# A change to a kernel

A Trainium2 kernel in raw Bass. Each change is traced through the code before it is run; then its result is given, and at the end why.

## The inputs

From the reference program:

~~~python
kernel_name = 'mk_adaln_ffn_d2_seqx_r8_a4fa26'
~~~

The reference program's inputs, by name, type and shape:

~~~text
x: float32 [4, 256, 128]
cond_1024: float32 [4, 128]
L0_cond_w_q: float32 [128, 128]
L0_cond_b_q: float32 [128]
L0_cond_w_k: float32 [128, 128]
L0_cond_b_k: float32 [128]
L0_cond_w_v: float32 [128, 128]
L0_cond_b_v: float32 [128]
L0_cond_w_o: float32 [128, 128]
L0_cond_b_o: float32 [128]
L0_cond_w_f1: float32 [128, 512]
L0_cond_b_f1: float32 [512]
L0_cond_w_f2: float32 [512, 128]
L0_cond_b_f2: float32 [128]
L0_cond_w_ada: float32 [128, 768]
L0_cond_b_ada: float32 [768]
L0_ffn_gate_w: float32 [64, 128]
L0_ffn_gate_bias: float32 [64]
L0_ffn_We_gate: float32 [64, 128, 64]
L0_ffn_We_up: float32 [64, 128, 64]
L0_ffn_We_down: float32 [64, 64, 128]
L0_ffn_Ws_gate: float32 [128, 64]
L0_ffn_Ws_up: float32 [128, 64]
L0_ffn_Ws_down: float32 [64, 128]
L1_cond_base_up: float32 [128, 128]
L1_cond_base_down: float32 [128, 128]
L1_cond_ln_gamma: float32 [128]
L1_cond_ln_beta: float32 [128]
L1_cond_W1: float32 [128, 128]
L1_cond_bias1: float32 [128]
L1_cond_W2: float32 [128, 4096]
L1_cond_bias2: float32 [4096]
L1_ffn_w_gate: float32 [384, 128]
L1_ffn_w_up: float32 [384, 128]
L1_ffn_w_down: float32 [128, 384]
~~~

## The kernel

This version passes the check below. Parts that the changes do not touch are left out, as marked.

~~~python
import math
from contextlib import ExitStack
import numpy as np
import concourse.bass as bass
from concourse import mybir
F32 = mybir.dt.float32
F32R = mybir.dt.float32r
I32 = mybir.dt.int32
ALU = mybir.AluOpType
ACT = mybir.ActivationFunctionType
X = mybir.AxisListType.X
EPS = 1e-7
# ... lines 13 to 20 left out
BIG = 1e30
def program(nc, a, out, cw_dram):
    x_d = a["x"].rearrange("b s d -> (b s) d")
    B, S, D = a["x"].shape
    TOK = B * S
    P = 128
    NT = TOK // P
# ... lines 28 to 30 left out
    FF = a["L0_cond_w_f1"].shape[1]
    KF = FF // P
    NE = a["L0_ffn_gate_w"].shape[0]
    NG = 8
    EG = NE // NG
# ... lines 36 to 41 left out
    HALF = 512
    PAIRS = NE // 2
    RING = 4
    WS = 4
    LAG = 3
    AHEAD = 2
    ctx = ExitStack()
    with ctx:
# ... lines 50 to 52 left out
        def sem(name):
            if name not in sems:
                sems[name] = ctx.enter_context(nc.semaphore(name))
            return sems[name]
        PS = ctx.enter_context(nc.psum_tensor("PS", [P, 8, HALF], F32))
        ident = sb("ident", [P, P])
# ... lines 59 to 70 left out
        w_f1 = sb("w_f1", [P, FF])
        b_f1 = sb("b_f1", [P, FF])
        w_f2 = sb("w_f2", [P, KF, D])
        b_f2 = sb("b_f2", [P, D])
        gate_w = sb("gate_w", [NE, D])
        gate_wT = sb("gate_wT", [P, NE])
        gate_b = sb("gate_b", [P, NE])
        ws_gate = sb("ws_gate", [P, 64])
        ws_up = sb("ws_up", [P, 64])
# ... lines 80 to 84 left out
        bias1 = sb("bias1", [P, 1])
# ... lines 86 to 89 left out
        q_w = sb("q_w", [P, 9, P])
        q_wT = sb("q_wT", [P, 9, P])
# ... lines 92 to 95 left out
        uT = sb("uT", [P, TOK])
        xT = sb("xT", [P, TOK])
        SQ = sb("SQ", [P, 3 * NT * D])
        qkv = sb("qkv", [P, 3, NT, D])
        BIG1 = sb("BIG1", [P, 2, NT * NH * 4 * HD])
        BIG2 = sb("BIG2", [P, NT * NH * 32])
        pexp = sb("pexp", [P, 4, 2 * HALF])
# ... lines 103 to 112 left out
        f1 = BIG1[:, 0, :].rearrange("p (t n) -> p t n", t=NT)
        f1T = BIG1[:, 1, :].rearrange("p (k n) -> p k n", k=KF)
        ringw = BIG1[:, 0, 0:RING * 3 * P].rearrange("p (s k n) -> p s k n", s=RING, k=3)
        ringc = BIG1[:, 1, :].rearrange("p (s n) -> p s n", s=RING)
        sil = SQ[:, 0:2 * HALF].rearrange("p (s n) -> p s n", s=2)
        tb = SQ[:, 2 * HALF:4 * HALF].rearrange("p (s n) -> p s n", s=2)
        hb = SQ[:, 4 * HALF:6 * HALF].rearrange("p (s n) -> p s n", s=2)
        hsplit = qkT[:, :, :, :, :].rearrange("p a b g n -> p (a b g n)")\
            .rearrange("p (s c n) -> p s c n", s=4, c=2)
        hTs = sb("hTs", [P, 2, TOK], F32R)
        wsplit = sb("wsplit", [P, WS, 3, 2, P], F32R)
# ... lines 124 to 129 stand in the diff
        cT = sb("cT", [P, B])
        hcT = sb("hcT", [P, B])
        nhf = nh[:, :, :].rearrange("p a n -> p (a n)")
        low = nhf[:, 0:HALF].rearrange("p (k b r) -> p k b r", k=4, b=B)
        lowT = nhf[:, HALF:2 * HALF].rearrange("p (k n) -> p k n", k=4)
        oaf = o_acc[:, :, :, :].rearrange("p t h c -> p (t h c)")
        down_e = oaf[:, 0:HALF].rearrange("p (b n) -> p b n", b=B)
        up_e = oaf[:, HALF:2 * HALF].rearrange("p (b n) -> p b n", b=B)
        gateF = BIG1[:, 0, 0:MI * TOK].rearrange("p (m n) -> p m n", m=MI)
        upF = BIG1[:, 1, 0:MI * TOK].rearrange("p (m n) -> p m n", m=MI)
        sgF = SQ[:, :].rearrange("p (m n) -> p m n", m=MI)
        g2F = qkv[:, :, :, :].rearrange("p a t d -> p a (t d)")
# ... lines 142 to 162 left out
        def pair_weights(sp, j, e0):
            for k, name in ((0, "L0_ffn_We_gate"), (1, "L0_ffn_We_up")):
                sp.dma_start(ringw[:, j, k, :].rearrange("p (e f) -> p e f", e=2),
                             a[name][bass.ds(e0, 2)].rearrange("e h f -> h e f")).then_inc(sem(f"w_loaded{j}"), 16)
            sp.dma_start(ringw[:, j, 2, :],
                         a["L0_ffn_We_down"][bass.ds(e0, 2)].rearrange("e f h -> (e f) h"))\
                .then_inc(sem(f"w_loaded{j}"), 16)
# ... lines 170 to 175 left out
        def _(sp):
# ... lines 177 to 186 left out
            for i, k in enumerate("qkv"):
# ... lines 188 to 190 left out
            sp.dma_start(bias1[:, :], a["L1_cond_bias1"].rearrange("(n a) -> n a", a=1),
# ... lines 192 to 196 left out
            load(q_w[:, 0:3, :], a["L1_ffn_w_up"].rearrange("(m p) i -> p m i", p=P), "ld_qw")
            load(q_w[:, 3:6, :], a["L1_ffn_w_gate"].rearrange("(m p) i -> p m i", p=P), "ld_qw")
            load(q_w[:, 6:9, :], a["L1_ffn_w_down"].rearrange("p (m i) -> p m i", m=3), "ld_qw")
            load(w_o[:, :], a["L0_cond_w_o"], "ld_o")
            load(b_o[:, :], row("L0_cond_b_o").to_broadcast([P, D]), "ld_o")
            load(w_f1[:, :], a["L0_cond_w_f1"], "ld_f1")
            load(b_f1[:, :], row("L0_cond_b_f1").to_broadcast([P, FF]), "ld_f1")
            load(w_f2[:, :, :], a["L0_cond_w_f2"].rearrange("(k p) n -> p k n", p=P), "ld_f2")
            load(b_f2[:, :], row("L0_cond_b_f2").to_broadcast([P, D]), "ld_f2")
            load(gate_b[:, :], row("L0_ffn_gate_bias").to_broadcast([P, NE]), "ld_gb")
            load(ws_gate[:, :], a["L0_ffn_Ws_gate"], "ld_sh")
            load(ws_up[:, :], a["L0_ffn_Ws_up"], "ld_sh")
            load(ws_down[:, :], a["L0_ffn_Ws_down"], "ld_sh")
            sp.wait_ge(sem("values_mm"), B * NH // 4)
            load(w2, a["L1_cond_W2"], "ld_w2")
            sp.wait_ge(sem("f2_mm"), 2)
            for j in range(RING):
                pair_weights(sp, j, 2 * j)
            sp.wait_ge(sem("cwT_ready"), 1)
            sp.dma_start(cw_dram, cwT[:, :]).then_inc(sem("cw_stored"), 16)
# ... lines 217 to 219 left out
            with sp.Fori(0, PAIRS // RING - 1) as it:
                for j in range(RING):
                    sp.wait_ge(sem("w_split"), RING * it + j + 1)
# ... lines 223 to 231 left out
        def _(pool):
            G = nc.gpsimd
            G.memset(ident[:, :], 0.0).then_inc(sem("pool_a"), 1)
# ... lines 235 to 238 left out
            G.affine_select(out=ident[:, :], in_=ident[:, :], compare_op=ALU.not_equal, fill=1.0, base=0,
# ... lines 240 to 248 left out
            for k in range(3):
                w = q_w[:, 3 * k:3 * k + 3, :].rearrange("p m (b c) -> p (m b) c", c=BLK)
                r = q_r[:, 12 * k:12 * k + 12].unsqueeze(2).to_broadcast([P, 12, BLK])
                s = q_s[:, 12 * k:12 * k + 12].unsqueeze(2).to_broadcast([P, 12, BLK])
                G.tensor_tensor(w, w, r, ALU.mult).then_inc(sem("wq_a"), 1)
                pool.wait_ge(sem("wq_a"), 3 * k + 1)
                G.tensor_scalar(w, w, ROUND, ROUND, ALU.add, ALU.subtract).then_inc(sem("wq_a"), 1)
                pool.wait_ge(sem("wq_a"), 3 * k + 2)
                G.tensor_tensor(w, w, s, ALU.mult).then_inc(sem("wq_a"), 1)
                pool.wait_ge(sem("wq_a"), 3 * k + 3)
            pool.wait_ge(sem("ar_ready"), 1)
            G.memset(low, 0.0).then_inc(sem("low_zero"), 1)
            def mixed(r, par, j, wait_slot=True):
# ... lines 262 to 264 left out
                G.tensor_tensor(hb[:, par, :], tb[:, par, :], ringc[:, j, par * HALF:(par + 1) * HALF], ALU.mult)\
                    .then_inc(sem("h_done"), 1)
            def expert_pair(it, j, peeled=False):
                pool.wait_ge(sem(f"mix_loaded{j}"), 32 * (it + 1))
                for par in range(2):
                    mixed(2 * (RING * it + j) + par, par, j, wait_slot=not (peeled and j == 0))
# ... lines 271 to 277 left out
        def _(pe):
            T = nc.tensor
# ... lines 280 to 282 left out
            for t in range(NT):
                m = T.transpose(PS[:, 6 + t // 4, (t % 4) * P:(t % 4 + 1) * P], xt[:, t, :], ident[:, :])
# ... lines 285 to 287 left out
            T.transpose(PS[:, 5, 0:B], cond[:, :], ident[0:B, 0:B]).then_inc(sem("condT_mm"), 1)
# ... lines 289 to 291 left out
            def modulation(b, c0, n, bank, col):
                T.matmul(PS[:, bank, col:col + n], condT[:, b:b + 1].to_broadcast([P, P]),
                         w_ada[:, c0:c0 + n], start=True, stop=False)
                return T.matmul(PS[:, bank, col:col + n], ones[0:1, :], b_ada[:, c0:c0 + n], start=False, stop=True)
# ... lines 296 to 300 left out
            T.transpose(PS[:, 5, 0:P], base_up[:, :], ident[:, :])
            T.transpose(PS[:, 5, P:P + NE], gate_w[:, :], ident[0:NE, 0:NE]).then_inc(sem("bup_mm"), 1)
            def transposed(src, ready, n, done):
                pe.wait_ge(sem(ready), n + 1)
                for t in range(4 * n, 4 * n + 4):
                    m = T.transpose(PS[:, n, (t % 4) * P:(t % 4 + 1) * P], src[:, t, :], ident[:, :])
                m.then_inc(sem(done), 1)
# ... lines 308 to 311 left out
            for t in range(NT):
# ... lines 313 to 316 left out
                T.matmul(PS[:, 2 + t % 2, 0:3 * D], uT[:, t * P:(t + 1) * P],
# ... lines 318 to 324 left out
            def qk_transposes(b):
                for i in range(TB):
                    for k, src in ((0, qs), (1, ks)):
# ... lines 328 to 331 left out
                        for g in range(4):
                            m = T.transpose(PS[:, 4, g * P:(g + 1) * P],
                                            src[:, b * TB + i, 4 * g:4 * g + 4, :, :]
                                            .rearrange("p h c d -> p (h c d)"), ident[:, :])
                        m.then_inc(sem("qkT_mm"), 1)
            NU = NH // 2
            def scores(n):
# ... lines 339 to 343 left out
                for kt in range(TB):
                    for j in range(2):
                        r0 = 32 * (2 * pr + j)
                        m = T.matmul(PS[:, 2 * (n % 2) + j, kt * S:(kt + 1) * S],
# ... lines 348 to 350 left out
            def values(grp):
# ... lines 352 to 356 left out
                for kt in range(TB):
                    for j in range(4):
                        m = T.matmul(PS[32 * j:32 * j + 32, 5 + grp % 2, 0:S],
# ... lines 360 to 363 left out
            def o_transposes(grp):
# ... lines 365 to 367 left out
                for i in range(TB):
                    m = T.transpose(PS[:, 7, (grp % 2) * S + i * P:(grp % 2) * S + (i + 1) * P],
                                    oT_sb[:, grp % 2, i * P:(i + 1) * P], ident[:, :])
# ... lines 371 to 387 left out
                transposed(u, "oh_ready", n, "ohT_mm")
            pe.wait_ge(sem("ld_o"), 32)
            for t in range(NT):
                if t % 4 == 0:
                    pe.wait_ge(sem("ohT_ready"), t // 4 + 1)
                m = T.matmul(PS[:, 2 + t // 4, (t % 4) * P:(t % 4 + 1) * P], uT[:, t * P:(t + 1) * P], w_o[:, :],
# ... lines 394 to 431 stand in the diff
                for r in range(R):
                    m = T.matmul(PS[:, 5, :].rearrange("p (k b r) -> p k b r", k=4, b=B)[:, k, :, r],
                                 w2v[:, k, :, r], hcT[:, :], start=True, stop=True)
            m.then_inc(sem("low_mm"), 1)
            pe.wait_ge(sem("low_ready"), 1)
            for k in range(4):
                m = T.transpose(PS[:, 6, k * P:(k + 1) * P], low[:, k, :, :].rearrange("p b r -> p (b r)"),
                                ident[:, :])
            m.then_inc(sem("lowT_mm"), 1)
            pe.wait_ge(sem("lowT_ready"), 1)
            for b in range(B):
                r0 = 32 * b
                T.matmul(PS[:, 4 + b, 0:P], lowT[r0:r0 + R, 2, :], lowT[r0:r0 + R, 3, :], start=True, stop=True)
# ... lines 445 to 455 stand in the diff
                if t % 4 == 0:
                    pe.wait_ge(sem("hT_ready"), t // 4 + 1)
# ... lines 458 to 472 stand in the diff
                                 skip_group_check=skip)
                return m
            def gate_up(q, par, j, first=False):
                x = hTs[:, :, par * HALF:(par + 1) * HALF]
                pe.wait_ge(sem("silu_done"), q - 1)
                three_pass(PS[:, par, :], wsplit[:, j, 0, :, :], x, P, True, True).then_inc(sem("gate_mm"), 1)
                pe.wait_ge(sem("t_done"), q - 1)
                three_pass(PS[:, 2 + par, :], wsplit[:, j, 1, :, :], x, P, True, True).then_inc(sem("up_mm"), 1)
            def down(q, slot, par, j, stop=False):
# ... lines 482 to 492 stand in the diff
                         skip_group_check=True).then_inc(sem("down_mm"), 1)
            pe.wait_ge(sem("hTs_ready"), 4)
            UNITS = 2 * PAIRS
            STEP = 8
            for r in range(LAG):
                if r % 2 == 0:
                    pe.wait_ge(sem("w_split"), r // 2 + 1)
                gate_up(r + 2, r % 2, r // 2 % WS)
            with pe.Fori(0, UNITS // STEP - 1) as it:
                for k in range(STEP):
                    if (k + LAG) % 2 == 0:
                        pe.wait_ge(sem("w_split"), STEP // 2 * it + (k + LAG) // 2 + 1)
                    gate_up(STEP * it + k + LAG + 2, (k + LAG) % 2, (k + LAG) // 2 % WS)
                    down(STEP * it + k + 2, k % 4, k % 2, k // 2 % WS)
            for k in range(STEP):
                r = UNITS - STEP + k
                if k + LAG < STEP:
                    if (k + LAG) % 2 == 0:
                        pe.wait_ge(sem("w_split"), (r + LAG) // 2 + 1)
# ... lines 512 to 514 left out
            for b in range(B):
                m = T.matmul(PS[:, b // 2, (b % 2) * S:(b % 2 + 1) * S], down_e[:, b, :], x1T[:, b * S:(b + 1) * S],
# ... lines 517 to 519 left out
            for b in range(B):
                if b % 2 == 0:
                    pe.wait_ge(sem("mid_ready"), b // 2 + 1)
                m = T.matmul(PS[:, 2 + b // 2, (b % 2) * S:(b % 2 + 1) * S], up_e[:, b, :],
# ... lines 524 to 526 left out
            for t in range(NT):
                m = T.transpose(PS[:, 4 + t // 4, (t % 4) * P:(t % 4 + 1) * P], x1T[:, t * P:(t + 1) * P], ident[:, :])
                if t % 4 == 3:
                    m.then_inc(sem("x1tok_mm"), 1)
            def spread_max(i):
                pe.wait_ge(sem("pmax_ready"), i + 1)
                T.matmul(PS[:, 7, (i % 4) * P:(i % 4 + 1) * P], gmx[:, i:i + 1].to_broadcast([P, P]), ident[:, :],
                         start=True, stop=True).then_inc(sem("max_mm"), 1)
            spread_max(0)
            for n in range(2 * MI):
# ... lines 537 to 540 left out
                T.matmul(PS[:, n, :], q_wT[:, 3 + n // 2, :], cq[:, n % 2 * HALF:(n % 2 + 1) * HALF],
                         start=True, stop=True).then_inc(sem("g_mm"), 1)
            for n in range(2 * MI):
                pe.wait_ge(sem("g_copied"), n + 1)
                T.matmul(PS[:, n, :], q_wT[:, n // 2, :], cq[:, n % 2 * HALF:(n % 2 + 1) * HALF],
# ... lines 546 to 550 left out
            for m in range(MI):
                pe.wait_ge(sem("oq_ready"), m + 1)
                for t in range(NT):
                    mm = T.matmul(PS[:, t // 4, (t % 4) * P:(t % 4 + 1) * P], gateF[:, m, t * P:(t + 1) * P],
                                  q_wT[:, 6 + m, :], start=(m == 0 and t % 4 == 0), stop=(m == MI - 1), skip_group_check=True)
# ... lines 556 to 558 left out
        def _(act):
            A = nc.scalar
            def copy_out(dst, bank, mm, value, done):
                act.wait_ge(sem(mm), value)
                A.activation(dst, PS[:, bank, :], ACT.Copy).then_inc(sem(done), 1)
            for n in range(2):
                copy_out(xT[:, n * HALF:(n + 1) * HALF], 6 + n, "xT_mm", n + 1, "xT_ready")
            act.wait_ge(sem("condT_mm"), 1)
            A.activation(condT[:, :], PS[:, 5, 0:B], ACT.Copy).then_inc(sem("condT_ready"), 1)
            act.wait_ge(sem("ld_x"), 16)
            A.activation(SQ[:, 0:TOK], flat(xt), ACT.Square).then_inc(sem("sqx_ready"), 1)
            act.wait_ge(sem("ada_mm"), 1)
            A.activation(ada[:, :, 0:2 * D], PS[:, 2:4, :].rearrange("p a (b n) -> p (a b) n", b=2), ACT.Copy)\
                .then_inc(sem("ada_ready"), 1)
            act.wait_ge(sem("bup_mm"), 1)
            A.activation(base_upT[:, :], PS[:, 5, 0:P], ACT.Copy).then_inc(sem("bup_ready"), 1)
            A.activation(gate_wT[:, :], PS[:, 5, P:P + NE], ACT.Copy).then_inc(sem("bup_ready"), 1)
# ... lines 576 to 581 stand in the diff
                act.wait_ge(sem(f"u{k + 1}_ready"), 2)
                A.activation(SQ[:, 0:TOK], flat(u), ACT.Square).then_inc(sem("squ_ready"), 1)
            norm_parts(0)
            for n in range(2):
                copy_out(uT[:, n * HALF:(n + 1) * HALF], n, "u1T_mm", n + 1, "u1T_ready")
            normed(0)
            for n in range(2):
                for k in range(3):
# ... lines 590 to 592 left out
                    A.activation(SQ[:, (k * NT + 4 * n) * D:(k * NT + 4 * n + 4) * D],
                                 qkv[:, k, 4 * n:4 * n + 4, :].rearrange("p t d -> p (t d)"), ACT.Square)\
                        .then_inc(sem("sqh_ready"), 1)
            for b in range(B):
                act.wait_ge(sem("ada2_mm"), b + 1)
                A.activation(ada[:, b, 2 * D:6 * D], PS[:, 4 + b, :], ACT.Copy).then_inc(sem("ada2_ready"), 1)
            for n in range(B * NH // 2):
                act.wait_ge(sem("scores_mm"), n + 1)
                if n >= 4:
                    act.wait_ge(sem("values_mm"), (n - 4) // 2 + 1)
                A.activation(pexp[:, n % 4, :], PS[:, 2 * (n % 2):2 * (n % 2) + 2, :].rearrange("p a n -> p (a n)"),
                             ACT.Exp, scale=1.0 / math.sqrt(HD)).then_inc(sem("exp_done"), 1)
            act.wait_ge(sem("on_ready"), 1)
            A.activation(SQ[:, 0:TOK], flat(ar), ACT.Square).then_inc(sem("sqo_ready"), 1)
            def projected(k):
                act.wait_ge(sem("ar_ready"), k + 1)
# ... lines 609 to 618 stand in the diff
            norm_parts(1)
            for n in range(2):
                copy_out(uT[:, n * HALF:(n + 1) * HALF], n, "u2T_mm", n + 1, "u2T_ready")
            normed(1)
            for t in range(NT):
                act.wait_ge(sem("f1T_mm"), t + 1)
                A.activation(f1T[:, :, t * P:(t + 1) * P], PS[:, t % 2, :].rearrange("p (k n) -> p k n", k=KF),
                             ACT.Copy).then_inc(sem("f1T_ready"), 1)
                if t == 0:
                    act.wait_ge(sem("nu_read"), 2)
                if t >= 2:
# ... lines 630 to 658 stand in the diff
            def high(r, par, slot, wait_slot=True):
                act.wait_ge(sem("h_done"), r + 1)
# ... lines 661 to 671 stand in the diff
                act.wait_ge(sem("t_done"), r + 1)
                silu(r + 2, par, P)
            def split_high(p, nj, turn, wait_slot=True):
                act.wait_ge(sem(f"w_loaded{nj}"), 48 * turn)
                if wait_slot:
                    act.wait_ge(sem("down_mm"), 2 * p)
                A.activation(wsplit[:, nj, :, 0, :], ringw[:, nj, :, :], ACT.Copy).then_inc(sem("w_high"), 1)
            def expert_units(it, first=False, last=False):
                for k in range(STEP):
# ... lines 681 to 684 left out
                    if k % 2 == 1 and not (last and j >= RING - AHEAD):
                        split_high(RING * it + j, (j + AHEAD) % RING, it + 1 + (j + AHEAD) // RING,
# ... lines 687 to 693 left out
            for n in range(2):
                act.wait_ge(sem("mid_mm"), n + 1)
                A.activation(midT[:, n * HALF:(n + 1) * HALF], PS[:, n, :], ACT.Gelu).then_inc(sem("mid_ready"), 1)
            for n in range(2):
                act.wait_ge(sem("x1tok_mm"), n + 1)
                A.activation(flat(x1tok)[:, n * HALF:(n + 1) * HALF], PS[:, 4 + n, :], ACT.Copy)\
                    .then_inc(sem("x1tok_ready"), 1)
            def rounded(dst, src, i):
                return A.activation(dst, src, ACT.Identity, bias=magic[:, 0:1], scale=qsc[:, i, 1:2])
            act.wait_ge(sem("qsc_ready"), 1)
            rounded(cq[:, HALF:TOK], cF[:, HALF:TOK], 0).then_inc(sem("cr_ready"), 1)
            for n in range(2 * MI):
                act.wait_ge(sem("g_mm"), n + 1)
                A.activation(gateF[:, n // 2, n % 2 * HALF:(n % 2 + 1) * HALF], PS[:, n, :], ACT.Copy)\
                    .then_inc(sem("g_copied"), 1)
            def up_copy(m):
                act.wait_ge(sem("u_mm"), 2 * m + 2)
                A.activation(upF[:, m, :], PS[:, 2 * m:2 * m + 2, :].rearrange("p a n -> p (a n)"), ACT.Copy)\
                    .then_inc(sem("u_copied"), 1)
            def sigmoid(m):
# ... lines 714 to 716 left out
                A.activation(sgF[:, m, :], gateF[:, m, :], ACT.Sigmoid, scale=qsc[:, 1, 2:3])\
                    .then_inc(sem("sig_ready"), 1)
            A.activation(sig_round[:, :], magic[:, :], ACT.Sigmoid).then_inc(sem("sig_table"), 1)
# ... lines 720 to 729 left out
            for m in range(MI):
                rounded(upF[:, m, :], upF[:, m, :], 2).then_inc(sem("ur_ready"), 1)
                act.wait_ge(sem("ur_ready"), m + 1)
                A.activation(upF[:, m, :], upF[:, m, :], ACT.Identity, bias=magic_neg[:, 0:1])\
# ... lines 734 to 737 left out
            act.wait_ge(sem("qsc_ready"), 5)
            for m in range(1, MI):
                rounded(sgF[:, m, :], sgF[:, m, :], 4).then_inc(sem("or_ready"), 1)
        @block.vector
        def _(dve):
            V = nc.vector
            steps = [0]
# ... lines 745 to 750 stand in the diff
                dve.wait_ge(sem(name), value)
            def rsqrt(y, s, t):
                step(V.tensor_scalar(y.bitcast(I32), s.bitcast(I32), -0.5, RSQRT_GUESS, ALU.mult, ALU.add))
                for _ in range(3):
                    step(V.tensor_tensor(t, y, y, ALU.mult))
                    step(V.scalar_tensor_tensor(t, t, -0.5, s, ALU.mult, ALU.mult))
# ... lines 757 to 761 left out
            def hyper_norm(k, src, shift, scale1):
# ... lines 763 to 765 left out
                tell(V.tensor_tensor(xc[:, :, :], src[:, :, :], over_d(s[:, 1, :]), ALU.subtract),
                     "xc_ready", k + 1)
                dve.wait_ge(sem("sqx_ready"), k + 1)
                step(V.tensor_reduce(s[:, 0, :], SQ[:, 0:TOK].rearrange("p (t d) -> p t d", t=NT), X, ALU.add))
# ... lines 770 to 784 left out
                step(V.tensor_reduce(s[:, 2, :], SQ[:, TOK:2 * TOK].rearrange("p (t d) -> p t d", t=NT), X, ALU.add))
                dve.wait_ge(sem("ln_ready"), k + 1)
                step(V.scalar_tensor_tensor(s[:, 10, :], s[:, 10, :], 0.5, s[:, 4, :], ALU.mult, ALU.mult))
                step(V.tensor_tensor(s[:, 12, :], s[:, 12, :], s[:, 10, :], ALU.subtract))
# ... lines 789 to 798 left out
                for n in range(2):
                    b = slice(2 * n, 2 * n + 2)
                    tell(V.tensor_tensor(by_batch(u)[:, b], by_batch(u)[:, b], ada_of(shift)[:, b], ALU.add),
                         f"u{k + 1}_ready", n + 1)
            def norm_clamp(k):
                dve.wait_ge(sem("squ_ready"), k + 1)
                tell(V.tensor_reduce(st[:, 15, :], SQ[:, 0:TOK].rearrange("p (t d) -> p t d", t=NT), X, ALU.add),
# ... lines 806 to 810 left out
            step(V.tensor_reduce(q_s[:, :], q_w[:, :, :].rearrange("p m (b c) -> p (m b) c", c=BLK), X, ALU.max,
# ... lines 812 to 819 left out
            for n in range(2):
                tiles = slice(HT * n, HT * n + HT)
                for t in range(HT * n, HT * n + HT):
                    dve.wait_ge(sem("qkv_mm"), t + 1)
                    V.scalar_tensor_tensor(qkv[:, :, t, :], PS[:, 2 + t % 2, 0:3 * D]
# ... lines 825 to 831 left out
                for k in range(3):
                    step(V.tensor_reduce(sq[:, k * W:(k + 1) * W],
                                         SQ[:, (k * NT + HT * n) * D:(k * NT + HT * n + HT) * D]
# ... lines 835 to 844 left out
                for k in range(2):
                    f = inv[:, k * W:(k + 1) * W].unsqueeze(2).to_broadcast([P, W, HD])
                    v = qkv[:, k, tiles, :].rearrange("p t (h d) -> p (t h) d", d=HD)
# ... lines 848 to 853 left out
                    tell(V.tensor_tensor(lo.bitcast(F32R), vv, hi, ALU.subtract), "qks_ready", 2 * n + k + 1)
                f = inv[:, 2 * W:3 * W].unsqueeze(2).to_broadcast([P, W, HD])
                v = qkv[:, 2, tiles, :].rearrange("p t (h d) -> p (t h) d", d=HD)
# ... lines 857 to 882 left out
            step(V.tensor_scalar(c_cond[:, :], cond[:, :], cst[:, 1:2], None, ALU.subtract))
# ... lines 884 to 913 left out
            step(V.tensor_reduce(n2, SQ[:, 0:TOK].rearrange("p (n d) -> p n d", d=HD), X, ALU.add))
# ... lines 915 to 917 left out
            for n in range(2):
                h = slice(n * TH // 2, (n + 1) * TH // 2)
# ... lines 920 to 926 left out
            def project(mm, bias, load_sem, factor):
                dve.wait_ge(sem(load_sem), 32)
                for t in range(NT):
                    if t % 4 == 0:
                        dve.wait_ge(sem(mm), t // 4 + 1)
                    ins = V.scalar_tensor_tensor(ar[:, t, :], PS[:, 2 + t // 4, (t % 4) * P:(t % 4 + 1) * P],
                                                 factor[:, t:t + 1], bias[:, :], ALU.mult, ALU.add)
                    if t < NT - 1:
                        ins.then_inc(sem("dve_p"), 1)
                return ins
            def low_bias():
                dve.wait_ge(sem("low_mm"), 1)
                dve.wait_ge(sem("low_zero"), 1)
                dve.wait_ge(sem("ld_b2"), 32)
                tell(V.tensor_tensor(low[:, :, :, 0:R],
                                     PS[:, 5, :].rearrange("p (k b r) -> p k b r", k=4, b=B)[:, :, :, 0:R],
                                     bias2[:, :, :].unsqueeze(2).to_broadcast([P, 4, B, R]), ALU.add), "low_ready", 1)
            def effective():
                dve.wait_ge(sem("eff_mm"), 1)
                dve.wait_ge(sem("bup_ready"), 2)
                V.tensor_tensor(down_e[:, :, :], PS[:, 4:8, 0:P],
                                base_down[:, :].unsqueeze(1).to_broadcast([P, B, D]), ALU.add)\
                    .then_inc(sem("eff_ready"), 1)
                V.tensor_tensor(up_e[:, :, :], PS[:, 4:8, P:2 * P],
                                base_upT[:, :].unsqueeze(1).to_broadcast([P, B, D]), ALU.add)\
                    .then_inc(sem("eff_ready"), 1)
            def gyro(k, src, gate, dst):
                s = st
                dve.wait_ge(sem("dve_p"), (NT - 1) * (k + 1))
# ... lines 956 to 963 stand in the diff
                step(V.tensor_reduce(s[:, 18, :], SQ[:, 0:TOK].rearrange("p (t d) -> p t d", t=NT), X, ALU.add))
                clamp_factor(s[:, 19, :], s[:, 18, :], s[:, 16, :])
                dve.wait_ge(sem("sqar_ready"), 2 * k + 2)
                step(V.tensor_reduce(s[:, 20, :], SQ[:, TOK:2 * TOK].rearrange("p (t d) -> p t d", t=NT), X, ALU.add))
                step(V.tensor_tensor(s[:, 21, :], s[:, 19, :], s[:, 19, :], ALU.mult))
                step(V.tensor_tensor(s[:, 21, :], s[:, 21, :], s[:, 20, :], ALU.mult))
# ... lines 970 to 983 left out
                step(V.tensor_scalar(s[:, 28, :], s[:, 0, :], -1.0, 1.0, ALU.mult, ALU.add))
                step(V.tensor_tensor(s[:, 28, :], s[:, 28, :], s[:, 22, :], ALU.mult))
                step(V.tensor_tensor(s[:, 28, :], s[:, 28, :], s[:, 25, :], ALU.mult))
                step(V.tensor_tensor(s[:, 27, :], s[:, 27, :], s[:, 25, :], ALU.mult))
                step(V.tensor_tensor(tmp[:, :, :], src[:, :, :], over_d(s[:, 27, :]), ALU.mult))
                step(V.tensor_tensor(wv[:, :, :], wv[:, :, :], over_d(s[:, 28, :]), ALU.mult))
# ... lines 990 to 996 stand in the diff
                dve.wait_ge(sem("f1_mm"), t + 1)
                V.scalar_tensor_tensor(f1[:, t, :], PS[:, 4 + t % 4, :], st[:, 14, t:t + 1], b_f1[:, :],
                                       ALU.mult, ALU.add).then_inc(sem("f1_raw"), 1)
            dve.wait_ge(sem("sqf_ready"), NT)
            clamp_factor(st[:, 14, :], st[:, 40, :], st[:, 16, :])
            tell(project("f2_mm", b_f2, "ld_f2", st[:, 14, :]), "ar_ready", 2)
            dve.wait_ge(sem("ar_ready"), 2)
            dve.wait_ge(sem("dve_p"), 2 * (NT - 1))
            V.memset(st[:, 41, :], 0.0).then_inc(sem("f2_raw"), 2)
            gyro(1, x1, G2, hmoe)
# ... lines 1007 to 1055 stand in the diff
            step(V.tensor_scalar(st[:, 30, :], st[:, 30, :], 1e-20, None, ALU.add))
            step(V.reciprocal(st[:, 31, :], st[:, 30, :]))
            step(V.tensor_tensor(rest, rest, over_d(st[:, 31, :], NT, NE), ALU.mult))
            V.tensor_scalar(tmp[:, :, 0:NE], rest, ROUTE_SCALE, None, ALU.mult).then_inc(sem("cw_ready"), 1)
            def product(q, par, m, dst, done):
                dve.wait_ge(sem("up_mm"), q + 1)
                dve.wait_ge(sem("silu_done"), q + 1)
                V.tensor_tensor(dst[0:m, par, :], sil[0:m, par, :], PS[0:m, 2 + par, :], ALU.mult)\
                    .then_inc(sem(done), 1)
            for n in range(2):
                h = slice(n * HALF, (n + 1) * HALF)
# ... lines 1067 to 1076 stand in the diff
            V.memset(st[:, 42, :], 0.0).then_inc(sem("t_done"), 2)
            def product_routed(r, par, wait_slot=True):
                if wait_slot:
                    dve.wait_ge(sem("h_done"), r - 1)
                product(r + 2, par, P, tb, "t_done")
            def low_part(r, par, slot):
                dve.wait_ge(sem("hi_done"), r + 1)
                V.tensor_tensor(hsplit[:, slot, 1, :], hb[:, par, :], hsplit[:, slot, 0, :].bitcast(F32),
                                ALU.subtract).then_inc(sem("lo_done"), 1)
            UNITS = 2 * PAIRS
            STEP = 8
            def split_low(p, j):
                dve.wait_ge(sem("w_high"), p + 1)
                V.tensor_tensor(wsplit[:, j, :, 1, :], ringw[:, j, :, :], wsplit[:, j, :, 0, :].bitcast(F32),
                                ALU.subtract).then_inc(sem("w_split"), 1)
            def expert_units(it, first=False, last=False):
                for k in range(STEP):
# ... lines 1094 to 1097 left out
                    if k % 2 == 1 and not (last and j >= RING - AHEAD):
                        split_low(RING * it + j + AHEAD, (j + AHEAD) % RING)
# ... lines 1100 to 1106 left out
            for n in range(2):
                dve.wait_ge(sem("down_mm"), NUQ)
                h = slice(n * HALF, (n + 1) * HALF)
                tell(V.tensor_tensor(x1T[:, h], xT[:, h], PS[:, 4 + n, :], ALU.add), "x1T_ready", n + 1)
            for n in range(2):
                dve.wait_ge(sem("ad_mm"), n + 1)
                h = slice(n * HALF, (n + 1) * HALF)
# ... lines 1114 to 1132 left out
            def integers(dst, src):
                return V.tensor_scalar(dst, src, ROUND, None, ALU.subtract)
            for n in range(2):
                step(absmax(pmax[:, 0, n:n + 1], cF[:, n * HALF:(n + 1) * HALF]))
            maxima(0, 2)
            scales(0)
            round_own(cq[:, 0:HALF], cF[:, 0:HALF], 0)
            integers(cq[:, 0:HALF], cq[:, 0:HALF]).then_inc(sem("cq_ready"), 1)
            dve.wait_ge(sem("cr_ready"), 1)
            integers(cq[:, HALF:TOK], cq[:, HALF:TOK]).then_inc(sem("cq_ready"), 1)
            guard(1, qsc[:, 0, 0:1])
            step(V.tensor_copy(qsc[:, 2, 3:4], qsc[:, 1, 3:4]))
            for n in range(2 * MI):
                dve.wait_ge(sem("g_copied"), n + 1)
                ins = absmax(pmax[:, 1, n:n + 1], gateF[:, n // 2, n % 2 * HALF:(n % 2 + 1) * HALF])
                step(ins)
# ... lines 1149 to 1156 left out
            def gated(m):
                dve.wait_ge(sem("sig_ready"), m + 1)
                step(V.tensor_scalar(sgF[:, m, :], sgF[:, m, :], 192.0, 192.0 + 65535.0 / 65536.0, ALU.add, ALU.min))
                step(V.scalar_tensor_tensor(g2F[:, m, :], sgF[:, m, :], 192.0, gateF[:, m, :],
                                            ALU.subtract, ALU.mult))
# ... lines 1162 to 1180 left out
            for m in range(MI):
# ... lines 1182 to 1184 left out
                step(V.scalar_tensor_tensor(sgF[:, m, :], g2F[:, m, :], ROUND, upF[:, m, :], ALU.subtract, ALU.mult))
# ... lines 1186 to 1194 left out
            for n in range(2):
                dve.wait_ge(sem("ffn_mm"), n + 1)
                h = slice(n * HALF, (n + 1) * HALF)
# ... lines 1198 to 1217 left out
~~~

## The check

Each version is built for the chip and then run in the instruction-level simulator with its race detector on. The run must end, and the outputs must be finite and agree with the reference within bounds. A version can fail by a data race, a semaphore race, a deadlock, NaN or inf, wrong values, a read of memory that it has not written, or a refusal by the build. The simulator fills memory that was never written with NaN and refuses most reads of bytes that still belong to an earlier tile. The race detector takes semaphore waits and drains, with what follows from them, as order. Queue order serves between TensorE's matmuls and transposes, except in the row-tile case below; on another engine it does not order a compute instruction's write after an earlier compute instruction's read, whatever the distance. It also counts as data races, when nothing orders them, two engines on one PSUM bank and 32-partition quadrant, reads included; two matmuls from different row tiles of one tiling mode into one bank and quadrant; and two Pool instructions in which different Q7 cores both read or both write the same 16 partitions, the cores being counted from each operand's start partition. A wait on an engine's compute instruction covers its earlier compute instructions. Most reads of SBUF or PSUM bytes last written under another tensor's name are refused, padding included.

## Change 1, to the kernel above

~~~diff
--- before.py
+++ after.py
@@ -124,6 +124,7 @@
         hmoe = u
         hT = uT
         cwT = ada[0:NE, :, :].rearrange("p b n -> p (b n)")[:, 0:TOK]
+        RT = qkv[:, :, :, :].rearrange("p a t d -> p (a t d)")
         c_cond = sb("c_cond", [B, D])
         csq = sb("csq", [B, D])
         cst = sb("cst", [B, 16])
@@ -394,38 +395,17 @@
                              start=True, stop=True)
                 if t % 4 == 3:
                     m.then_inc(sem("wo_mm"), 1)
-            for n in range(2):
-                transposed(u, "u2_ready", n, "u2T_mm")
-            pe.wait_ge(sem("ld_f1"), 32)
-            for t in range(NT):
-                if t % 4 == 0:
-                    pe.wait_ge(sem("u2T_ready"), t // 4 + 1)
-                if t >= 4:
-                    pe.wait_ge(sem("f1_raw"), t - 3)
-                T.matmul(PS[:, 4 + t % 4, :], uT[:, t * P:(t + 1) * P], w_f1[:, :], start=True, stop=True)\
-                    .then_inc(sem("f1_mm"), 1)
-            for t in range(NT):
-                pe.wait_ge(sem("f1_raw"), t + 1)
-                if t >= 2:
-                    pe.wait_ge(sem("f1T_ready"), t - 1)
-                for k in range(KF):
-                    m = T.transpose(PS[:, t % 2, k * P:(k + 1) * P], f1[:, t, k * P:(k + 1) * P], ident[:, :])
-                m.then_inc(sem("f1T_mm"), 1)
-            pe.wait_ge(sem("ld_f2"), 32)
-            for t in range(NT):
-                pe.wait_ge(sem("f1T_ready"), t + 1)
-                for k in range(KF):
-                    m = T.matmul(PS[:, 2 + t // 4, (t % 4) * P:(t % 4 + 1) * P], f1T[:, k, t * P:(t + 1) * P],
-                                 w_f2[:, k, :], start=(k == 0), stop=(k == KF - 1))
-                if t % 4 == 3:
-                    m.then_inc(sem("f2_mm"), 1)
-            pe.wait_ge(sem("f1_raw"), NT)
             pe.wait_ge(sem("ccond_ready"), 1)
             T.transpose(PS[:, 4, 0:B], c_cond[:, :], ident[0:B, 0:B]).then_inc(sem("cT_mm"), 1)
             pe.wait_ge(sem("cT_ready"), 1)
             pe.wait_ge(sem("ld_w1"), 32)
             T.matmul(PS[:, 4, 16:16 + B], w1[:, :], cT[:, :], start=True, stop=True).then_inc(sem("hc_mm"), 1)
+            pe.wait_ge(sem("wq_a"), 9)
+            for i in range(9):
+                m = T.transpose(PS[:, 5 + i // 4, (i % 4) * P:(i % 4 + 1) * P], q_w[:, i, :], ident[:, :])
+            m.then_inc(sem("wqT_mm"), 1)
             pe.wait_ge(sem("hcT_ready"), 1)
+            pe.wait_ge(sem("wqT_ready"), 1)
             pe.wait_ge(sem("ld_w2"), 16)
             w2v = w2.rearrange("p (k d r) -> p k d r", k=4, r=R)
             for k in range(4):
@@ -445,11 +425,32 @@
                 m = T.matmul(PS[:, 4 + b, P:2 * P], lowT[r0:r0 + R, 1, :], lowT[r0:r0 + R, 0, :],
                              start=True, stop=True)
             m.then_inc(sem("eff_mm"), 1)
-            pe.wait_ge(sem("wq_a"), 9)
+            for n in range(2):
+                transposed(u, "u2_ready", n, "u2T_mm")
+            pe.wait_ge(sem("ld_f1"), 32)
             pe.wait_ge(sem("eff_ready"), 2)
-            for i in range(9):
-                m = T.transpose(PS[:, 5 + i // 4, (i % 4) * P:(i % 4 + 1) * P], q_w[:, i, :], ident[:, :])
-            m.then_inc(sem("wqT_mm"), 1)
+            for t in range(NT):
+                if t % 4 == 0:
+                    pe.wait_ge(sem("u2T_ready"), t // 4 + 1)
+                if t >= 4:
+                    pe.wait_ge(sem("f1_raw"), t - 3)
+                T.matmul(PS[:, 4 + t % 4, :], uT[:, t * P:(t + 1) * P], w_f1[:, :], start=True, stop=True)\
+                    .then_inc(sem("f1_mm"), 1)
+            for t in range(NT):
+                pe.wait_ge(sem("f1_raw"), t + 1)
+                if t >= 2:
+                    pe.wait_ge(sem("f1T_ready"), t - 1)
+                for k in range(KF):
+                    m = T.transpose(PS[:, t % 2, k * P:(k + 1) * P], f1[:, t, k * P:(k + 1) * P], ident[:, :])
+                m.then_inc(sem("f1T_mm"), 1)
+            pe.wait_ge(sem("ld_f2"), 32)
+            for t in range(NT):
+                pe.wait_ge(sem("f1T_ready"), t + 1)
+                for k in range(KF):
+                    m = T.matmul(PS[:, 2 + t // 4, (t % 4) * P:(t % 4 + 1) * P], f1T[:, k, t * P:(t + 1) * P],
+                                 w_f2[:, k, :], start=(k == 0), stop=(k == KF - 1))
+                if t % 4 == 3:
+                    m.then_inc(sem("f2_mm"), 1)
             for n in range(2):
                 transposed(hmoe, "h0_ready", n, "hT_mm")
             for t in range(NT):
@@ -458,15 +459,19 @@
                 m = T.matmul(PS[:, 4, t * NE:(t + 1) * NE], hT[:, t * P:(t + 1) * P], gate_wT[:, :],
                              start=True, stop=True)
             m.then_inc(sem("route_mm"), 1)
-            pe.wait_ge(sem("wqT_ready"), 1)
+            pe.wait_ge(sem("f2_raw"), 2)
+            pe.wait_ge(sem("ld_sh"), 48)
+            for par in range(2):
+                tok = slice(par * HALF, (par + 1) * HALF)
+                T.matmul(PS[0:64, par, :], ws_gate[:, :], hT[:, tok], start=True, stop=True).then_inc(sem("gate_mm"), 1)
+                T.matmul(PS[0:64, 2 + par, :], ws_up[:, :], hT[:, tok], start=True, stop=True)\
+                    .then_inc(sem("up_mm"), 1)
             pe.wait_ge(sem("cw_ready"), 1)
             for t in range(NT):
                 m = T.transpose(PS[0:NE, 6 + t // 4, (t % 4) * P:(t % 4 + 1) * P],
                                 tmp[:, :, 0:NE][:, t, :], ident[:, :])
             m.then_inc(sem("cwT_mm"), 1)
-            pe.wait_ge(sem("f2_raw"), 2)
             pe.wait_ge(sem("logits_read"), 1)
-            pe.wait_ge(sem("ld_sh"), 48)
             def three_pass(dst, w, x, n, start, stop, skip=False):
                 for i, (cw_, cx) in enumerate(((0, 0), (0, 1), (1, 0))):
                     m = T.matmul(dst, w[:, cw_, 0:n], x[:, cx, :], start=(start and i == 0), stop=(stop and i == 2),
@@ -482,11 +487,6 @@
                 pe.wait_ge(sem("lo_done"), q - 1)
                 three_pass(PS[:, 4 + par, :], wsplit[:, j, 2, :, :], hsplit[:, slot, :, :], P, False, stop, True)\
                     .then_inc(sem("down_mm"), 1)
-            for par in range(2):
-                tok = slice(par * HALF, (par + 1) * HALF)
-                T.matmul(PS[0:64, par, :], ws_gate[:, :], hT[:, tok], start=True, stop=True).then_inc(sem("gate_mm"), 1)
-                T.matmul(PS[0:64, 2 + par, :], ws_up[:, :], hT[:, tok], start=True, stop=True)\
-                    .then_inc(sem("up_mm"), 1)
             for par in range(2):
                 pe.wait_ge(sem("shared_done"), par + 1)
                 T.matmul(PS[:, 4 + par, :], ws_down[:, :], hb[0:64, par, :], start=True, stop=False,
@@ -576,6 +576,10 @@
             def norm_parts(k):
                 act.wait_ge(sem("xc_ready"), k + 1)
                 A.activation(SQ[:, TOK:2 * TOK], flat(xc), ACT.Square).then_inc(sem("sqc_ready"), 1)
+                if k == 1:
+                    act.wait_ge(sem("lowT_mm"), 1)
+                    A.activation(lowT[:, :, :].rearrange("p k n -> p (k n)"), PS[:, 6, :], ACT.Copy)\
+                        .then_inc(sem("lowT_ready"), 1)
                 act.wait_ge(sem("ratio_ready"), k + 1)
                 A.activation(st[:, 10, :], st[:, 9, :], ACT.Ln).then_inc(sem("ln_ready"), 1)
             def normed(k):
@@ -609,10 +613,19 @@
                 A.activation(SQ[:, 0:TOK], flat(ar), ACT.Square).then_inc(sem("sqar_ready"), 1)
                 act.wait_ge(sem("wv_ready"), k + 1)
                 A.activation(SQ[:, TOK:2 * TOK], flat(wv), ACT.Square).then_inc(sem("sqar_ready"), 1)
+                if k == 0:
+                    act.wait_ge(sem("wqT_mm"), 1)
+                    A.activation(q_wT[:, :, :].rearrange("p k n -> p (k n)"),
+                                 PS[:, 5:8, :].rearrange("p a n -> p (a n)")[:, 0:9 * P], ACT.Copy)\
+                        .then_inc(sem("wqT_ready"), 1)
                 act.wait_ge(sem("na_ready"), k + 1)
                 A.activation(st[:, 24, :], st[:, 23, :], ACT.Tanh).then_inc(sem("tanh_ready"), 1)
             for n in range(2):
                 copy_out(uT[:, n * HALF:(n + 1) * HALF], n, "ohT_mm", n + 1, "ohT_ready")
+            act.wait_ge(sem("cT_mm"), 1)
+            A.activation(cT[:, :], PS[:, 4, 0:B], ACT.Copy).then_inc(sem("cT_ready"), 1)
+            act.wait_ge(sem("hc_mm"), 1)
+            A.activation(hcT[:, :], PS[:, 4, 16:16 + B], ACT.Gelu, bias=bias1[:, 0:1]).then_inc(sem("hcT_ready"), 1)
             projected(0)
             act.wait_ge(sem("x1_ready"), 1)
             A.activation(SQ[:, 0:TOK], flat(x1), ACT.Square).then_inc(sem("sqx_ready"), 1)
@@ -630,29 +643,18 @@
                     act.wait_ge(sem("sqf_ready"), t - 1)
                 A.activation(SQ[:, TOK + t % 2 * FF:TOK + (t % 2 + 1) * FF], f1[:, t, :], ACT.Square, accum_out=st[:, 40, t:t + 1])\
                     .then_inc(sem("sqf_ready"), 1)
-            act.wait_ge(sem("cT_mm"), 1)
-            A.activation(cT[:, :], PS[:, 4, 0:B], ACT.Copy).then_inc(sem("cT_ready"), 1)
-            act.wait_ge(sem("hc_mm"), 1)
-            A.activation(hcT[:, :], PS[:, 4, 16:16 + B], ACT.Gelu, bias=bias1[:, 0:1]).then_inc(sem("hcT_ready"), 1)
             projected(1)
-            act.wait_ge(sem("lowT_mm"), 1)
-            A.activation(lowT[:, :, :].rearrange("p k n -> p (k n)"), PS[:, 6, :], ACT.Copy)\
-                .then_inc(sem("lowT_ready"), 1)
-            act.wait_ge(sem("wqT_mm"), 1)
-            A.activation(q_wT[:, :, :].rearrange("p k n -> p (k n)"),
-                         PS[:, 5:8, :].rearrange("p a n -> p (a n)")[:, 0:9 * P], ACT.Copy)\
-                .then_inc(sem("wqT_ready"), 1)
+            for j in range(AHEAD):
+                act.wait_ge(sem(f"w_loaded{j}"), 48)
+                A.activation(wsplit[:, j, :, 0, :], ringw[:, j, :, :], ACT.Copy).then_inc(sem("w_high"), 1)
             for n in range(2):
                 copy_out(hT[:, n * HALF:(n + 1) * HALF], n, "hT_mm", n + 1, "hT_ready")
+            act.wait_ge(sem("route_mm"), 1)
+            A.activation(RT[:, 0:NT * NE], PS[:, 4, :], ACT.Sigmoid).then_inc(sem("logits_read"), 1)
             for n in range(2):
                 act.wait_ge(sem("hT_ready"), n + 1)
                 A.activation(hTs[:, 0, n * HALF:(n + 1) * HALF], hT[:, n * HALF:(n + 1) * HALF], ACT.Copy)\
                     .then_inc(sem("hTs_ready"), 1)
-            act.wait_ge(sem("route_mm"), 1)
-            A.activation(SQ[:, 0:NT * NE], PS[:, 4, :], ACT.Sigmoid).then_inc(sem("logits_read"), 1)
-            act.wait_ge(sem("cwT_mm"), 1)
-            A.activation(cwT[:, :], PS[0:NE, 6:8, :].rearrange("p a n -> p (a n)"), ACT.Copy)\
-                .then_inc(sem("cwT_ready"), 1)
             def silu(q, par, m):
                 act.wait_ge(sem("gate_mm"), q + 1)
                 A.activation(sil[0:m, par, :], PS[0:m, par, :], ACT.Silu).then_inc(sem("silu_done"), 1)
@@ -661,11 +663,11 @@
                 if wait_slot:
                     act.wait_ge(sem("down_mm"), r - 1)
                 A.activation(hsplit[:, slot, 0, :], hb[:, par, :], ACT.Copy).then_inc(sem("hi_done"), 1)
-            for j in range(AHEAD):
-                act.wait_ge(sem(f"w_loaded{j}"), 48)
-                A.activation(wsplit[:, j, :, 0, :], ringw[:, j, :, :], ACT.Copy).then_inc(sem("w_high"), 1)
             silu(0, 0, 64)
             silu(1, 1, 64)
+            act.wait_ge(sem("cwT_mm"), 1)
+            A.activation(cwT[:, :], PS[0:NE, 6:8, :].rearrange("p a n -> p (a n)"), ACT.Copy)\
+                .then_inc(sem("cwT_ready"), 1)
             UNITS = 2 * PAIRS
             STEP = 8
             def silu_routed(r, par):
@@ -745,6 +747,11 @@
             def step(ins):
                 steps[0] += 1
                 ins.then_inc(sem("dve_step"), 1)
+                dve.wait_ge(sem("dve_step"), steps[0])
+            def go(ins):
+                steps[0] += 1
+                ins.then_inc(sem("dve_step"), 1)
+            def settle():
                 dve.wait_ge(sem("dve_step"), steps[0])
             def tell(ins, name, value):
                 ins.then_inc(sem(name), 1)
@@ -956,8 +963,6 @@
                 if k == 0:
                     dve.wait_ge(sem("ada2_ready"), B)
                 tell(V.tensor_tensor(by_batch(wv), by_batch(ar), ada_of(gate), ALU.mult), "wv_ready", k + 1)
-                if k == 1:
-                    low_bias()
                 step(V.tensor_tensor(tmp[:, :, :], src[:, :, :], wv[:, :, :], ALU.mult))
                 step(V.tensor_reduce(s[:, 17, :], tmp[:, :, :], X, ALU.add))
                 dve.wait_ge(sem("sqar_ready"), 2 * k + 1)
@@ -990,7 +995,9 @@
             tell(project("wo_mm", b_o, "ld_o", st[:, 14, :]), "ar_ready", 1)
             gyro(0, xt, G1, x1)
             tell(V.tensor_tensor(x1[:, :, :], tmp[:, :, :], wv[:, :, :], ALU.add), "x1_ready", 1)
+            low_bias()
             hyper_norm(1, x1, SH2, SC2)
+            effective()
             norm_clamp(1)
             dve.wait_ge(sem("ld_f1"), 32)
             for t in range(NT):
@@ -1007,49 +1014,56 @@
             for n in range(2):
                 h = slice(4 * n, 4 * n + 4)
                 tell(V.tensor_tensor(hmoe[:, h, :], tmp[:, h, :], wv[:, h, :], ALU.add), "h0_ready", n + 1)
-            effective()
+            for j in range(AHEAD):
+                dve.wait_ge(sem("w_high"), j + 1)
+                V.tensor_tensor(wsplit[:, j, :, 1, :], ringw[:, j, :, :], wsplit[:, j, :, 0, :].bitcast(F32),
+                                ALU.subtract).then_inc(sem("w_split"), 1)
             dve.wait_ge(sem("logits_read"), 1)
             dve.wait_ge(sem("ld_gb"), 16)
             NTE = NT * NE
-            prob = SQ[:, 0:NTE]
-            biased = SQ[:, NTE:2 * NTE]
+            prob = RT[:, 0:NTE]
+            biased = RT[:, NTE:2 * NTE]
             step(V.tensor_tensor(biased.rearrange("p (t e) -> p t e", t=NT), prob.rearrange("p (t e) -> p t e", t=NT),
                                  gate_b[:, :].unsqueeze(1).to_broadcast([P, NT, NE]), ALU.add))
             G8 = NT * NG
             grp = biased.rearrange("p (g e) -> p g e", e=EG)
-            a1 = SQ[:, 2 * NTE:2 * NTE + G8 * 4].rearrange("p (g e) -> p g e", e=4)
-            b1 = SQ[:, 3 * NTE:3 * NTE + G8 * 4].rearrange("p (g e) -> p g e", e=4)
-            step(V.tensor_tensor(a1, grp[:, :, 0:4], grp[:, :, 4:8], ALU.max))
+            a1 = RT[:, 2 * NTE:2 * NTE + G8 * 4].rearrange("p (g e) -> p g e", e=4)
+            b1 = RT[:, 3 * NTE:3 * NTE + G8 * 4].rearrange("p (g e) -> p g e", e=4)
+            go(V.tensor_tensor(a1, grp[:, :, 0:4], grp[:, :, 4:8], ALU.max))
             step(V.tensor_tensor(b1, grp[:, :, 0:4], grp[:, :, 4:8], ALU.min))
             for w in (2, 1):
-                t1 = SQ[:, 4 * NTE:4 * NTE + G8 * w].rearrange("p (g e) -> p g e", e=w)
-                step(V.tensor_tensor(t1, a1[:, :, 0:w], a1[:, :, w:2 * w], ALU.min))
+                t1 = RT[:, 4 * NTE:4 * NTE + G8 * w].rearrange("p (g e) -> p g e", e=w)
+                go(V.tensor_tensor(t1, a1[:, :, 0:w], a1[:, :, w:2 * w], ALU.min))
+                go(V.tensor_tensor(b1[:, :, 0:w], b1[:, :, 0:w], b1[:, :, w:2 * w], ALU.max))
                 step(V.tensor_tensor(a1[:, :, 0:w], a1[:, :, 0:w], a1[:, :, w:2 * w], ALU.max))
-                step(V.tensor_tensor(b1[:, :, 0:w], b1[:, :, 0:w], b1[:, :, w:2 * w], ALU.max))
                 step(V.tensor_tensor(b1[:, :, 0:w], b1[:, :, 0:w], t1, ALU.max))
             GW = NG + TOPK - TOPG
-            gs = SQ[:, 5 * NTE:5 * NTE + NT * GW].rearrange("p (t g) -> p t g", t=NT)
-            gr = SQ[:, 5 * NTE + 128:5 * NTE + 128 + NT * GW].rearrange("p (t g) -> p t g", t=NT)
-            m8 = SQ[:, 5 * NTE + 256:5 * NTE + 256 + NT * 8].rearrange("p (t g) -> p t g", t=NT)
+            gs = RT[:, 5 * NTE:5 * NTE + NT * GW].rearrange("p (t g) -> p t g", t=NT)
+            gr = RT[:, 5 * NTE + 128:5 * NTE + 128 + NT * GW].rearrange("p (t g) -> p t g", t=NT)
+            m8 = RT[:, 5 * NTE + 256:5 * NTE + 256 + NT * 8].rearrange("p (t g) -> p t g", t=NT)
             step(V.memset(gs, -BIG))
             step(V.tensor_tensor(gs[:, :, 0:NG], a1[:, :, 0].rearrange("p (t g) -> p t g", t=NT),
                                  b1[:, :, 0].rearrange("p (t g) -> p t g", t=NT), ALU.add))
             for t in range(NT):
-                step(V.max(m8[:, t, :], gs[:, t, 0:NG]))
+                go(V.max(m8[:, t, :], gs[:, t, 0:NG]))
+            settle()
             step(V.memset(m8[:, :, TOPG:8], -BIG))
             for t in range(NT):
-                step(V.match_replace(gr[:, t, :], m8[:, t, :], gs[:, t, :], 2 * BIG))
+                go(V.match_replace(gr[:, t, :], m8[:, t, :], gs[:, t, :], 2 * BIG))
+            settle()
             step(V.tensor_tensor(gr, gr, gs, ALU.is_equal))
             step(V.tensor_scalar(gr, gr, -BIG, None, ALU.mult))
             step(V.tensor_tensor(biased.rearrange("p (t g e) -> p t g e", t=NT, g=NG),
                                  biased.rearrange("p (t g e) -> p t g e", t=NT, g=NG),
                                  gr[:, :, 0:NG].unsqueeze(3).to_broadcast([P, NT, NG, EG]), ALU.add))
             cand = biased.rearrange("p (t e) -> p t e", t=NT)
-            rest = SQ[:, 2 * NTE:3 * NTE].rearrange("p (t e) -> p t e", t=NT)
-            for t in range(NT):
-                step(V.max(m8[:, t, :], cand[:, t, :]))
-            for t in range(NT):
-                step(V.match_replace(rest[:, t, :], m8[:, t, :], cand[:, t, :], 2 * BIG))
+            rest = RT[:, 2 * NTE:3 * NTE].rearrange("p (t e) -> p t e", t=NT)
+            for t in range(NT):
+                go(V.max(m8[:, t, :], cand[:, t, :]))
+            settle()
+            for t in range(NT):
+                go(V.match_replace(rest[:, t, :], m8[:, t, :], cand[:, t, :], 2 * BIG))
+            settle()
             step(V.tensor_tensor(rest, rest, cand, ALU.not_equal))
             step(V.tensor_tensor(rest, rest, prob.rearrange("p (t e) -> p t e", t=NT), ALU.mult))
             step(V.tensor_reduce(st[:, 30, :], rest, X, ALU.add))
@@ -1067,10 +1081,6 @@
                 dve.wait_ge(sem("hTs_ready"), n + 1)
                 V.tensor_tensor(hTs[:, 1, h], hT[:, h], hTs[:, 0, h].bitcast(F32), ALU.subtract)\
                     .then_inc(sem("hTs_ready"), 1)
-            for j in range(AHEAD):
-                dve.wait_ge(sem("w_high"), j + 1)
-                V.tensor_tensor(wsplit[:, j, :, 1, :], ringw[:, j, :, :], wsplit[:, j, :, 0, :].bitcast(F32),
-                                ALU.subtract).then_inc(sem("w_split"), 1)
             for q in range(2):
                 product(q, q, 64, hb, "shared_done")
             dve.wait_ge(sem("shared_done"), 2)
~~~

### Trace

1. The hunks in order.
 - Setup: `RT`, a flat view of `qkv`, 3*8*128 = 3072 columns.
 - PE first hunk: the cT/hc matmuls (bank 4), q_w transposes (banks 5-7) and low/lowT/eff matmuls move ahead of the u2 transposes, f1, f1T and f2. `wqT_ready` is awaited before the low matmuls, `eff_ready` before f1. `pe.wait_ge(sem("f1_raw"), NT)` goes.
 - PE second hunk: shared gate/up matmuls (banks 0-3) move ahead of the cwT transposes, behind `f2_raw` and `ld_sh`.
 - ACT: the lowT copy goes into `norm_parts(1)`, the q_wT copy into `projected(0)`, cT/hcT before `projected(0)`; `w_high` copies come early; the routing sigmoid into `RT` now precedes the hTs copies; the cwT copy follows silu(0), silu(1).
 - DVE: `go` and `settle` are new. `low_bias()` precedes `hyper_norm(1)` and `effective()` follows it. The w_split subtractions precede routing. Routing works in `RT`, with several `step` calls turned into `go`.

2. RT bounds. NTE = 8*64 = 512 and G8 = 64. The highest part is m8: 5*512 + 256 + 64 = 2880, below 3072. Parts a1 (1024..1280), b1 (1536..1792), t1 (2048..), gs (2560..) and gr (2688..) are disjoint. `rest` (1024..1536) covers a1 after a1 is dead. Whether another buffer is a view of `qkv` is decided by left-out lines. Readable uses of `qkv` end with attention, before `h0_ready`, and `g2F` comes later. This closes on what is printed.

3. Can the moved chain deadlock? PE after `wo_mm` waits `ccond_ready`, transposes into bank 4 and waits `cT_ready`. ACT gives that right after the ohT copies, before `projected(0)`. The q_w transposes need `wq_a` 9, which Pool reaches before its `ar_ready` wait. ACT in `projected(0)` then meets `wqT_mm`, gives `wqT_ready`, and goes on to tanh. DVE finishes gyro(0), gives `x1_ready` and enters `low_bias`: `low_mm` needs `hcT_ready`, `wqT_ready` and `ld_w2`, and SP's load of w2 waits only for `values_mm`. `low_zero` needs `ar_ready` 1, already given. `low_ready` lets PE write bank 6; ACT, inside `norm_parts(1)` after `xc_ready` 2, meets `lowT_mm`. PE then does eff, and DVE `effective()` meets `eff_mm` and `bup_ready`. No cycle.

4. PSUM on that path. q_w transposes write banks 5-7: 9*128 = 1152 columns, so 5, 6 and 128 columns of 7. ACT reads them before `wqT_ready`, awaited before the bank 5 matmuls. Bank 6 is rewritten by lowT after that same wait, and read by ACT before `lowT_ready`. The eff matmuls use bank 4+b, one row group per bank, so no two row tiles share a bank. DVE reads 4:8, and f1 waits `eff_ready` 2 before writing 4-7; u2T uses 0 and 1 meanwhile. Closed by `pe.wait_ge(sem("eff_ready"), 2)`.

5. The removed `f1_raw` NT wait. The f1T loop still waits `f1_raw` t+1, at t = 7 value 8. Nothing lost.

6. The low buffers during `hyper_norm(1)`. Pool's memset of `low` was already free to run from `ar_ready` 1 on, beside the old `hyper_norm(1)`. What else `nh` or `o_acc` are viewed as stands in left-out lines; no printed line of `hyper_norm` names them.

7. Early shared matmuls. Banks 0 and 1 were read by the hT copies, covered by `hT_ready` before the routing matmuls; banks 2 and 3 by DVE project, covered by `f2_raw` 2. `silu(0)` writes SQ[0:512], whose last readers (gyro reductions) precede `h0_ready`. Routing no longer lives in SQ, so nothing there is overwritten. Closed.

8. Early w_high/w_split. `w_loaded{j}` follows `f2_mm` 2 on SP, with no dependence on later ACT or DVE work. ACT gives `w_high` 1, 2 and DVE gives `w_split` 1, 2. The counts used by PE are unchanged.

9. The `go` sequence. Does each overlap have a wait? First pair: `go(V.tensor_tensor(a1, ...max))` and `step(... b1 ... min)` both read grp and write disjoint parts; the step's wait covers both.
 Loop w = 2: `go(V.tensor_tensor(t1, a1[:, :, 0:w], a1[:, :, w:2 * w], ALU.min))` reads a1 elements 0..3 of every group. `go(b1[0:2] = max(b1[0:2], b1[2:4]))` touches b1 only. Then `step(V.tensor_tensor(a1[:, :, 0:w], ...max))` writes a1 elements 0 and 1.
 `go` increments `dve_step` without a wait: with s the count before, t1 gives s+1, b1 s+2, and the a1 write issues with DVE having waited only for s. The wait for s+3 comes after the a1 write. So a write of a1[0:2] follows a read of the same bytes by t1 with no wait between. One instruction lies between, but on VectorE the stated check does not take queue order for a write after a read, at any distance. The same at w = 1, on a1[0:1]. The next b1 write reads t1 and b1 after a full wait, which is ordered. The t1/a1 pair stays open on every schedule.

10. The other `go` loops. The eight `V.max` write distinct m8 rows, then `settle()`, then the memset. The match_replace rows of gr and rest are distinct and settled before use. m8 is rewritten by the second `V.max` loop after steps. These close.

11. hTs. ACT now does `logits_read` first and then two hTs copies, each incrementing `hTs_ready`. DVE: n = 0 waits 1, then its subtraction increments the same `hTs_ready`; n = 1 waits 2. Formerly `logits_read`, after both ACT copies, had covered them. Now between `logits_read` and this loop DVE waits only on `ld_gb` and its own steps. Value 2 can be ACT's first plus DVE's first, so the wait can be met by different increments, and the read of hTs[:, 0, 512:1024] is not covered by it. A second fault, a semaphore race, later in DVE's stream.

12. Weighing. Two faults stand. The a1 overwrite after an unwaited read, in the first w = 2 trip, is independent of timing and comes before the `hTs_ready` loop in DVE's order. The `hTs_ready` wait at n = 1 is the second. The forecast is that the race detector stops on the a1 pair, a data race; the semaphore race is the runner-up.

Verdict before the run: it fails with a data race (chance of passing: 4 in 100).

### Result

The version failed with a semaphore race.

~~~text
SemaphoreRace: DVE (I-3020) waits for semaphore $204 hTs_ready >= 2, which can be met by Activation (I-1725) (incremented it to 2) and also by DVE (I-3018) (incremented it to 3): on hardware the wait may pass after either.
~~~

## Trying a fix

Step 11: I-1725 is ACT's second increment of `hTs_ready`, I-3018 DVE's first, and I-3020 the n = 1 wait. DVE must see both ACT copies before it increments. The a1 overwrite of step 9, not named in the message, gets its missing wait too.

~~~diff
--- before.py
+++ after.py
@@ -1035,5 +1035,5 @@
                 t1 = RT[:, 4 * NTE:4 * NTE + G8 * w].rearrange("p (g e) -> p g e", e=w)
                 go(V.tensor_tensor(t1, a1[:, :, 0:w], a1[:, :, w:2 * w], ALU.min))
-                go(V.tensor_tensor(b1[:, :, 0:w], b1[:, :, 0:w], b1[:, :, w:2 * w], ALU.max))
+                step(V.tensor_tensor(b1[:, :, 0:w], b1[:, :, 0:w], b1[:, :, w:2 * w], ALU.max))
                 step(V.tensor_tensor(a1[:, :, 0:w], a1[:, :, 0:w], a1[:, :, w:2 * w], ALU.max))
                 step(V.tensor_tensor(b1[:, :, 0:w], b1[:, :, 0:w], t1, ALU.max))
@@ -1079,5 +1079,5 @@
             for n in range(2):
                 h = slice(n * HALF, (n + 1) * HALF)
-                dve.wait_ge(sem("hTs_ready"), n + 1)
+                dve.wait_ge(sem("hTs_ready"), 2)
                 V.tensor_tensor(hTs[:, 1, h], hT[:, h], hTs[:, 0, h].bitcast(F32), ALU.subtract)\
                     .then_inc(sem("hTs_ready"), 1)
~~~

At n = 0 only ACT's two copies can bring `hTs_ready` to 2; DVE's increments are ordered after that wait, so both waits are sound. ACT needs nothing from this loop for its copies, and PE still gets 4. The b1 step covers the t1 read before a1 is written, with `steps` counting alike. The remaining risk is a hidden conflict in left-out views, chiefly `nh`, `o_acc` or `qkv`. Chance of passing: 85 in 100.

The patched version passed the check.

The pass confirms the `hTs_ready` repair in the simulator; the patched version was not run on a chip. It cures the fault, but DVE's first subtraction no longer overlaps ACT's second copy. "DVE must see both ACT copies before it increments" is too strong: separate semaphores for the two engines' increments would also do. The `step` on b1 gives up one overlap in each trip, and no run tested that hunk alone.

## Why change 1 failed

For a wait for at least a count, an increment that it does not count is safe when it is ordered after the wait, or after the increments that the wait counted. This is a settled point about the race detector. Before the change, ACT issued both copies ahead of the sigmoid that increments `logits_read`, and DVE waited for `logits_read` before routing, so DVE's own increments came after ACT's.

A chip could be harmed too. The Trainium skill's page "Trainium Architecture — The Big Picture" says that engines synchronise only through semaphores, so the second subtraction could read `hTs[:, 0, 512:1024]` before ACT writes it. DVE's long routing makes that unlikely in time but does not order it (not run).

The trace in hindsight. Step 11 found the reported race with the right arithmetic. Step 12 ranked the overlap of step 9, inside DVE's queue, first and forecast a data race, and the run did not bear that out. The message named only the semaphore, and the patched version adds a wait before the a1 write, so neither run supports the claim that the pair would be reported. For a chip, the Trainium skill's page "VectorE: DVE Perf Modes" describes a DRAIN between ops but says that an op which is not held starts earlier. The stale reads that it measured are reads after writes; this pair is a write after a read, and it was not run on a chip.

The printed code also showed a semaphore with two incrementing engines, a wait value below the total and no order between the increments.

To carry over. When a reorder moves the increment of one semaphore (`logits_read`) ahead of other work on its engine, check every later wait that the old position covered, above all waits on a semaphore that two engines increment.
